# A change to a kernel

A Trainium2 kernel in raw Bass. Each change is traced through the code before it is run; then its result is given, and at the end why.

## The inputs

From the reference program:

~~~python
kernel_name = 'mk_decoder_postln_d1_seqx_r4_000eb5'
~~~

The reference program's inputs, by name, type and shape:

~~~text
x: float32 [1, 2048, 256]
ctx_1024: float32 [1, 1601, 256]
L0_attn_Wq: float32 [256, 512]
L0_attn_Wk: float32 [256, 512]
L0_attn_Wv: float32 [256, 512]
L0_attn_Wo: float32 [512, 256]
L0_attn_bo: float32 [256]
L0_xattn_Wq: float32 [256, 256]
L0_xattn_bq: float32 [256]
L0_xattn_Wk: float32 [256, 256]
L0_xattn_bk: float32 [256]
L0_xattn_Wv: float32 [256, 256]
L0_xattn_bv: float32 [256]
L0_xattn_Wo: float32 [256, 256]
L0_xattn_bo: float32 [256]
L0_ffn_gate_w: float32 [16, 256]
L0_ffn_w1: float32 [16, 128, 256]
L0_ffn_w3: float32 [16, 128, 256]
L0_ffn_w2: float32 [16, 256, 128]
L0_ffn_sw1: float32 [128, 256]
L0_ffn_sw3: float32 [128, 256]
L0_ffn_sw2: float32 [256, 128]
~~~

## The kernel

This version passes the check below. Parts that the changes do not touch are left out, as marked.

~~~python
from contextlib import ExitStack
import concourse.bass as bass
from concourse import mybir
F32 = mybir.dt.float32
BF16 = mybir.dt.bfloat16
F32R = mybir.dt.float32r
I32 = mybir.dt.int32
U32 = mybir.dt.uint32
ALU = mybir.AluOpType
ACT = mybir.ActivationFunctionType
X = mybir.AxisListType.X
XY = mybir.AxisListType.XY
P = 128
SEQ, DIM = 2048, 256
KEYS = 1601
TILES = SEQ // P
CHUNK = 512
CHUNKS = SEQ // CHUNK
TPC = CHUNK // P
DK = DIM // P
# ... lines 21 to 24 left out
C_HEADS, C_DH = 16, 16
C_SCALE = C_DH ** -0.5
GROUP = 4
GROUPS = C_HEADS // GROUP
KT = -(-KEYS // P)
LASTK = KEYS - (KT - 1) * P
VW = P // GROUP
SPLIT = 3
LEVELS = 2
SROWS = SPLIT * C_DH
MROW = P // 2 - 1
Q_LEVEL = (0, 1, 0)
K_LEVEL = (0, 0, 1)
SIDES = 2
HALF = P // SIDES
PAIRS = GROUP // SIDES
# ... lines 41 to 44 left out
PER_STEP = UNITS // KT
LEAD = KT + 2
FRONT = TILES + 8
# ... lines 48 to 54 stand in the diff
MOVE_NUM_AT = 3
INVERT_AT = 6
MOVE_DEN_AT = 7
DEN = CHUNK * GROUP // P
EXPERTS, HID, TOPK = 16, 128, 4
# ... lines 60 to 67 left out
STAGE_TILES = tuple(TPC * STAGE_OF.count(s) for s in range(STAGES))
STAGE_FIRST = tuple(TPC * STAGE_OF.index(s) for s in range(STAGES))
STAGE_HALF = tuple(n // 2 for n in STAGE_TILES)
# ... lines 71 to 109 left out
def krows(kt):
    return P if kt < KT - 1 else LASTK
def buffer(G):
    return (G + 1) % GROUPS
assert SLOT_TILES <= LISTED <= P and X_SLOTS % Y_SIGNALS == 0 and Y_SLOTS % Y_SIGNALS == 0
assert len(WORK) == TILES + SLOT_TILES and KNOWN_OWNERS % EXPERT_LOAD == 0
assert LASTK > 0 and REST * TPC <= CHUNK and UNITS == PER_STEP * KT
def decoder_layer(nc, a, out):
    with ExitStack() as ctx:
        def sb(name, shape, dt=F32):
            return ctx.enter_context(nc.sbuf_tensor(name, shape, dt))
        def sem(name):
            return ctx.enter_context(nc.semaphore(name))
# ... lines 123 to 128 left out
        zeros_d = nc.dram_tensor("zeros_d", (P, TILES * EXPERTS), F32).ap()
# ... lines 130 to 136 left out
        x_sb = x_rows[:, :, 0:DIM]
# ... lines 138 to 156 left out
        bo_row, bv_row, boc_row = rows[:, 0, :], rows[:, 1, :], rows[:, 2, :]
# ... lines 158 to 168 left out
        before = sb("before", [P, P], F32R)
# ... lines 170 to 176 left out
        KW, VALS = C_HEADS // SIDES * KEYS, KT * C_HEADS * VW
        region1 = as_written.enter_context(nc.sbuf_tensor("region1", [P, KW + VALS], F32))
# ... lines 179 to 181 left out
        region2 = as_written.enter_context(nc.sbuf_tensor("region2", [P, (3 * GROUP + 4 * PAIRS) * CHUNK], F32))
# ... lines 183 to 193 left out
        in_key_product.enter_context(nc.sbuf_tensor("place_of_ekT_and_xk", [P, EK_XK], F32))
        xT_part = in_key_product.enter_context(nc.sbuf_tensor("xT_part", [P, LEVELS, DK, SEQ], F32R))
        wk_part = in_key_product.enter_context(nc.sbuf_tensor("wk_part", [P, LEVELS, DK, S_HID], F32R))
        in_key_product.enter_context(nc.sbuf_tensor(
# ... lines 198 to 201 left out
        in_context.enter_context(nc.sbuf_tensor("place_of_ekT_and_xk_still", [P, EK_XK], F32))
# ... lines 203 to 205 left out
        w_all = for_experts.enter_context(
            nc.sbuf_tensor("w_all", [P, (EXPERTS + W_GAP) * W_PARTS, DIM], F32))
# ... lines 208 to 211 left out
        kstack = sb("kstack", [P, C_HEADS // SIDES, KEYS], F32R)
        sb("place_of_vals_and_prob", [P, VALS + 3 * GROUP * CHUNK])
        qstack = sb("qstack", [P, 4, PAIRS, CHUNK], F32R)
# ... lines 215 to 217 left out
        wq_part = in_attention.enter_context(nc.sbuf_tensor("wq_part", [P, LEVELS, DK, S_HID], F32R))
        xq_part = in_attention.enter_context(nc.sbuf_tensor("xq_part", [P, LEVELS, XQ_RING, DK, P], F32R))
# ... lines 220 to 245 left out
        over = sb("over", [P, 2 * STAGE_TILES[0], EXPERTS])
# ... lines 247 to 257 left out
        def sems(*names):
            return [sem(n) for n in names]
        ld_xT = sems(*(f"ld_xT{n}" for n in range(CHUNKS)))
        ld_wk, ld_w, ld_x, ld_ctx, ld_bias, idle_ready = sems("ld_wk", "ld_w", "ld_x", "ld_ctx", "ld_bias", "idle_ready")
        (consts_ready, zeros_ready, x_biased, kT_ready, kmax_ready, k_exp, xk_ready, xk_copied, ekT_ready,
         ek_copied, ctx_ready, ctx_copied, fold_ready, fold_copied) = sems(
            "consts_ready", "zeros_ready", "x_biased", "kT_ready", "kmax_ready", "k_exp", "xk_ready",
            "xk_copied", "ekT_ready", "ek_copied", "ctx_ready", "ctx_copied", "fold_ready", "fold_copied")
        rounded, key_split, x_split, ek_split = sems("rounded", "key_split", "x_split", "ek_split")
# ... lines 267 to 273 stand in the diff
            "b_var", "b_rstd", "x1_ready", "x1T_ready", "x1T_copied", "qp_ready", "qf_copied", "q_split")
        q_written = sems(*(f"q_written{f}" for f in range(DK)))
        q_stacked = sems(*(f"q_stacked{g}" for g in range(GROUPS)))
        (max_scores, max_read, neg_ready, max_stacked, ring_full, ring_read,
         pv_done, num_copied, num_moved, den_in, attn_ready, den_ready, den_written, den_moved, last_attn_ready, max_written, co_ready, co_read, c_var,
         c_rstd, x2_ready) = sems(
# ... lines 280 to 282 left out
        gate_centred, gate_exp, zero_ready, chosen_ready, slots_ready, order_ready, order_written, order_in = sems(
            "gate_centred", "gate_exp", "zero_ready", "chosen_ready", "slots_ready", "order_ready", "order_written",
            "order_in")
        cleared_rows, sorted_cleared, x1_biased = sems("cleared_rows", "sorted_cleared", "x1_biased")
        scattered = [sems(f"scattered{s}a", f"scattered{s}b") for s in range(STAGES)]
        ld_we = sems(*(f"ld_we{n}" for n in range(EXPERTS // 4)))
        ld_ws = sem("ld_ws")
        ld_in = sems(*(f"ld_in{n}" for n in range(X_SIGNALS)))
        y_stored = sems(*(f"y_stored{n}" for n in range(Y_SIGNALS)))
        ld_given = sems(*(f"ld_given{n}" for n in range(G_SLOTS)))
        x2T_ready, x2T_copied, logits_ready, logits_copied, rank_ready, rank_copied = sems(
            "x2T_ready", "x2T_copied", "logits_ready", "logits_copied", "rank_ready",
            "rank_copied")
        (xT_ready, xT_copied, h_ready, tanh_ready, silu_ready, act_ready, actT_ready, actT_copied,
         y_done, y_copied, shared_added, combined, d_var, d_rstd, out_ready, out_written) = sems(
# ... lines 298 to 300 left out
        num_turned, rows_divided, attn_turned, half_attn_ready = sems(
# ... lines 302 to 305 left out
        STEPS = CHUNKS * GROUPS * KT
        CHUNK_STEPS = GROUPS * KT
        def units_until(step):
            return min(CHUNKS * GROUPS * UNITS, PER_STEP * (step + 1 + LEAD))
        EXTRA = {}
        PROJ_AT = (12, 15, 18, 21)
        for c in range(CHUNKS - 1):
# ... lines 313 to 320 left out
            for at, what, which_one in jobs:
                assert first + at not in EXTRA
# ... lines 323 to 328 left out
        LAST_GROUP = KT * (CHUNKS * GROUPS - 1)
        WIDE_FROM = STEP_SLOT[LAST_GROUP]
        WIDE_RING = tuple((WIDE_FROM + k) % 3 for k in range(3)) + (4, 5, 6, 7)
        assert units_until(LAST_GROUP - 3) == CHUNKS * GROUPS * UNITS
# ... lines 333 to 340 left out
            return slot(step, GROUP)
        def unit_bank(u):
# ... lines 343 to 352 stand in the diff
        def units_at(i):
            return [2 * (i - FIRST_UNIT_AT) + n for n in range(2)] if i >= FIRST_UNIT_AT else [None, None]
        LAST = {1: (("proj", 0), ("proj", 1)), 6: (("x2T", 0), ("x2T", 1)), 7: (("logits", 0),), 11: (("rank", 0),)}
        IN_TURN = []
        for i in range(-AHEAD, len(WORK) + BEHIND):
            IN_TURN.extend(LAST.get(i, ()))
            if i + AHEAD < len(WORK):
                IN_TURN.append(("tile", i + AHEAD))
        def turn_bank(what, k):
            return bank(4 + IN_TURN.index((what, k)) % 2)
        def shared_until(i):
            return sum(kind == "shared" for kind, _ in WORK[:i])
        def experts_until(i):
            return sum(kind == "expert" for kind, _ in WORK[:i])
# ... lines 367 to 369 left out
        for i, t in COMBINE_AT.items():
# ... lines 371 to 375 left out
            else:
                i = len(WORK) - TILES + t
                assert WORK[i] == ("shared", t)
# ... lines 379 to 388 left out
        assert sum(len(rows) for rows in SORT_AT.values()) == GATE_FIRST * TOPK and max(SORT_AT) < STEPS
        LOADS_AT = {}
        for G, places in ((13, ((4, 0), (5, 1), (10, 2), (11, 3))),
                          (14, ((4, 4), (5, 5), (6, 6), (8, 7), (10, 12), (11, 13), (12, 14))),
                          (15, ((1, 15), (4, 8), (5, 9), (8, 10), (9, 11)))):
            for kt, e in places:
                LOADS_AT[KT * G + kt] = e
# ... lines 396 to 400 left out
        def unit(u):
            G, v = divmod(u, UNITS)
            if v >= TPC * PAIRS * MAIN:
                return G, v - TPC * PAIRS * MAIN, None, MAIN
            qt, rest = divmod(v, PAIRS * MAIN)
            return (G, rest // MAIN, qt, rest % MAIN)
        def stack_keys(queue, f, side):
            half = slice(C_HEADS // SIDES // DK * f, C_HEADS // SIDES // DK * (f + 1))
            for b in range(SPLIT):
                row = HALF * side + C_DH * b
                queue.dma_start(kstack[row:row + C_DH, half, :].bitcast(F32),
                                kparts_d[K_LEVEL[b], f * P:(f + 1) * P, :].rearrange("(h s d) n -> s d h n", s=SIDES, d=C_DH)[side]
                                ).then_inc((k_stacked, k_rest)[f], 16)
        @block.sync
        def _(sp):
# ... lines 416 to 420 left out
            sp.dma_start(x_sb[:, :, :], a["x"].rearrange("(t p) n -> p t n", p=P)).then_inc(ld_x, 16)
# ... lines 422 to 425 left out
            for row, name in ((bo_row, "L0_attn_bo"), (bv_row, "L0_xattn_bv"), (boc_row, "L0_xattn_bo")):
                sp.dma_start(row[:, :], a[name].rearrange("(a n) -> a n", a=1).broadcast_to([P, DIM])).then_inc(ld_bias, 16)
            sp.dma_start(bq_c[:, :], a["bq2"]).then_inc(ld_bias, 16)
            sp.dma_start(bk_c[:, :], a["bk2"]).then_inc(ld_bias, 16)
            for k in range(DK):
                sp.dma_start(gate_wT[:, k, :], a["gateT"][k * P:(k + 1) * P, :]).then_inc(ld_bias, 16)
            sp.wait_ge(zero_ready, 3)
            sp.dma_start(ones_d, ones[:, :].bitcast(F32)).then_inc(ones_written, 16)
            sp.dma_start(zeros_d, zero_gate[:, :, :].rearrange("p t e -> p (t e)")).then_inc(zeros_written, 16)
# ... lines 435 to 456 stand in the diff
                    sp.dma_start(qstack[HALF * side + SROWS:HALF * side + MROW, first:last, :, :].bitcast(F32)
                                 .rearrange("r b p n -> r (b p n)"),
                                 zeros_d.rearrange("(o a) b -> o (a b)", o=1)[:, 0:n].broadcast_to([MROW - SROWS, n])
                                 ).then_inc(q_cleared, 16)
            clear_queries(1, GROUPS)
            def stack_queries(G):
                c, g = divmod(G, GROUPS)
                if G == GROUPS - 1:
# ... lines 465 to 467 left out
                if G >= 4:
                    sp.wait_ge(ring_full, emptied(KT * (G - 3) - 1, GROUP - 1))
                for b in range(SPLIT):
                    for side in range(SIDES):
                        row = HALF * side + C_DH * b
                        sp.dma_start(
                            qstack[row:row + C_DH, buffer(G), :, :].bitcast(F32),
                            qparts_d[Q_LEVEL[b], g * GROUP * C_DH:(g + 1) * GROUP * C_DH, c * CHUNK:(c + 1) * CHUNK
                                     ].rearrange("(h s d) n -> s d h n", s=SIDES, d=C_DH)[side]
                        ).then_inc(q_stacked[g], 16)
            def stack_max(G):
                sp.wait_ge(neg_ready, G + 1)
                if G >= 2:
                    sp.wait_ge(max_stacked, 16 * SIDES * (G - 1))
                sp.dma_start(max_d[G % 2].rearrange("w (a q) -> a w q", q=VW), negT[:, G % 2, :]).then_inc(max_written, 16)
                sp.wait_ge(max_written, 16 * (G + 1))
                for side in range(SIDES):
                    row = HALF * side + MROW
                    sp.dma_start(
                        qstack[row:row + 1, buffer(G), :, :].bitcast(F32).rearrange("o p n -> o (p n)"),
                        max_d[G % 2].rearrange("(o s w) n -> o s (w n)", o=2, s=SIDES)[0:1, side]).then_inc(max_stacked, 16)
            def move_num(G):
                c, g = divmod(G, GROUPS)
                k, first = divmod(g * GROUP * C_DH, P)
# ... lines 492 to 496 left out
                sp.dma_start(den[:, G % 2, :], numT[C_DH:P:VW, :].rearrange("h (r n) -> h r n", n=DEN)
                             ).then_inc(den_in, 16)
                for h in range(GROUP):
                    sp.dma_start(num_c[first + C_DH * h:first + C_DH * (h + 1), k, :],
                                 numT[VW * h:VW * h + C_DH, :]).then_inc(num_moved, 16)
# ... lines 502 to 507 left out
            def spread_den(G):
                k, first = divmod(G % GROUPS * GROUP * C_DH, P)
                sp.wait_ge(den_written, 16 * (G + 1))
                sp.dma_start(den_c[first:first + GROUP * C_DH, k, :],
                             den_d[G % 2].rearrange("h (o n) -> h o n", o=1).broadcast_to([GROUP, C_DH, CHUNK])
                             ).then_inc(den_moved, 16)
            for c in range(CHUNKS):
                for f in range(DK):
# ... lines 516 to 518 left out
                    if c == 0:
                        sp.wait_ge(q_written[f], 16)
                        for G in range(GROUPS // DK * f, GROUPS // DK * (f + 1)):
# ... lines 522 to 527 stand in the diff
                for n, name in enumerate(("w1T", "w3T")):
                    sp.dma_start(w_all[:, place:place + DK, n * HID:(n + 1) * HID],
                                 a[name][:, e, :].rearrange("(k p) n -> p k n", p=P)).then_inc(ld_we[e // 4], 16)
                sp.dma_start(w_all[:, place + DK, :], a["w2T"][:, e, :]).then_inc(ld_we[e // 4], 16)
            def load_shared():
                for n, name in enumerate(("sw1T", "sw3T")):
# ... lines 534 to 552 left out
            def all_sorted(stage):
                for half in range(2):
                    sp.wait_ge(scattered[stage][half], 16 * TOPK * STAGE_HALF[stage])
# ... lines 556 to 587 left out
            for s in range(STEPS):
# ... lines 589 to 608 left out
                if s in LOADS_AT:
                    e = LOADS_AT[s]
                    if e < BELOW:
                        sp.wait_ge(ring_full, emptied(KT * G - 1, GROUP - 1))
                    else:
                        sp.wait_ge(pv_done, KT * (CHUNKS * GROUPS - 2))
# ... lines 615 to 617 left out
            for i in range(-X_AHEAD, len(WORK) + BEHIND):
# ... lines 619 to 624 left out
                for t in NORMED_AT.get(i - 1, ()):
# ... lines 626 to 635 left out
        def _(pool):
# ... lines 637 to 641 left out
            pool.memset(context, 0.0).then_inc(zeros_ready, 1)
# ... lines 643 to 662 left out
            for t in range(0, TILES, TPC):
                some = slice(t, t + TPC)
# ... lines 665 to 682 stand in the diff
                pool.tensor_tensor(rstd[:, at:at + w], var_eps[:, at:at + w], half_neg[:, 0:w],
                                   ALU.pow).then_inc(done, 1)
            def mark(stage, half, j):
                n = STAGE_HALF[stage]
                at = STAGE_FIRST[stage] + half * n
                if j >= 1:
                    pool.wait_ge(scattered[stage][half], 16 * j * n)
# ... lines 690 to 692 left out
            def scatter(stage, half, t, j):
                row = last_rows[:, j, t - GATE_FIRST, :] if stage == STAGES - 1 else x_rows[:, t, :]
                pool.indirect_dma_start(out=sorted_d[:, :],
                                        out_offset=bass.IndirectOffsetOnAxis(ap=slots[:, t, j:j + 1], axis=0),
                                        in_=row, in_offset=None).then_inc(scattered[stage][half], 16)
# ... lines 698 to 701 left out
            def copy_last_rows(j):
                pool.wait_ge(x2_ready, TILES)
                link(pool.tensor_copy(last_rows[:, j, :, 0:DIM], x_sb[:, GATE_FIRST:TILES, :]))
            def sort_row(stage, j, t):
                half, first = divmod(t, STAGE_HALF[stage])
# ... lines 707 to 709 left out
                if first == 0 and stage < STAGES - 1:
                    mark(stage, half, j)
                scatter(stage, half, STAGE_FIRST[stage] + t, j)
# ... lines 713 to 738 left out
            def add_value_bias(t):
                r = krows(t)
                pool.wait_ge(vc_copied, t + 1)
                pool.tensor_tensor(vals[0:r, :, t, :, 0:C_DH], vals[0:r, :, t, :, 0:C_DH],
                                   bv_row[0:r, :].rearrange("p (g h d) -> p g h d", g=GROUPS, h=GROUP),
                                   ALU.add).then_inc(vals_ready, 1)
            def split_query_tile(t):
                n = t % XQ_RING
                pool.wait_ge(rounded, ROUNDED_Q + 2 + t - XQ_RING)
                pool.tensor_tensor(xq_part[:, 1, n, :, :], xT[:, :, t * P:(t + 1) * P], xq_part[:, 0, n, :, :].bitcast(F32),
                                   ALU.subtract).then_inc(x_split, 1)
            pool.wait_ge(zeros_ready, 2)
            for i in range(FRONT):
                if XQ_RING <= i + 1 < TILES:
                    split_query_tile(i + 1)
                t = i - 4
                if 0 <= t < TILES:
                    pool.wait_ge(b_rstd, t + 1)
                    pool.tensor_scalar(x_sb[:, t, :], resid[:, t % 2, :], meanvar[:, t % TPC, 0:1],
                                       rstd[:, t % TPC:t % TPC + 1], ALU.subtract, ALU.mult).then_inc(x1_ready, 1)
                for c, f in queries_at(i - 1):
# ... lines 760 to 762 left out
                    half = slice(f * CHUNK, (f + 1) * CHUNK)
                    pool.tensor_tensor(qpart[:, 1, half], qf[:, half], qpart[:, 0, half].bitcast(F32), ALU.subtract).then_inc(q_split, 1)
                t = i - TURN_X - 1
                if 0 <= t < TILES:
                    pool.wait_ge(x1T_ready, t + 1)
# ... lines 768 to 778 stand in the diff
            def divide(c, k):
                pool.wait_ge(den_moved, 16 * (GROUPS * c + GROUPS // DK * (k + 1)))
# ... lines 781 to 784 left out
            def add_attention(c, t):
                at = TPC * c + t
                pool.wait_ge(ring_read, extra_slot("proj", (c, t)) + 1)
                pool.tensor_tensor(x_sb[:, at, :], proj[:, t, :], x_sb[:, at, :], ALU.add).then_inc(co_read, 1)
            def normalise(c):
                pool.wait_ge(c_rstd, c + 1)
                for t in range(TPC):
                    at = TPC * c + t
                    pool.tensor_scalar(x_sb[:, at, :], x_sb[:, at, :], meanvar[:, t, 0:1], rstd[:, t:t + 1],
                                       ALU.subtract, ALU.mult).then_inc(x2_ready, 1)
            for s in range(STEPS):
                c, at = divmod(s, CHUNK_STEPS)
                if at == 2 * KT + 9:
# ... lines 798 to 836 left out
        def _(act):
# ... lines 838 to 855 left out
            act.wait_ge(xk_ready, 1)
            for k in range(DK):
                act.activation(xk[:, k, :], bank(6 + k), ACT.Copy).then_inc(xk_copied, 1)
            act.wait_ge(ld_bias, 16 * 7)
            def copy_keys(f):
                act.wait_ge(kc_ready, f + 1)
                act.activation(kf[:, f, :], psum[:, 4 * f * CHUNK:4 * f * CHUNK + KEYS], ACT.Identity,
                               bias=bk_c[:, f:f + 1]).then_inc(kc_copied, 1)
            def copy_values(t):
                r = krows(t)
                act.wait_ge(vc_ready, t + 1)
                act.activation(vals[0:r, :, t, :, 0:C_DH],
                               bank(vals_bank(t))[0:r, 0:DIM].rearrange("p (g h d) -> p g h d", g=GROUPS, h=GROUP),
                               ACT.Copy).then_inc(vc_copied, 1)
            copy_keys(0)
            for i in range(FRONT):
                if i in STACKED_AT:
                    f = STACKED_AT.index(i)
                    act.wait_ge(k_written, 16 * LEVELS * (f + 1))
                    stack_keys(act, f, 1)
                for c, f in queries_at(i - 1):
                    act.wait_ge(qp_ready, DK * c + f + 1)
                    if c == 0:
                        act.wait_ge(k_written, 16 * LEVELS * DK)
                    else:
                        act.wait_ge(q_split, DK * (c - 1) + f + 1)
                        act.wait_ge(q_written[f], 16 * c)
# ... lines 883 to 892 stand in the diff
                        act.wait_ge(qn_ready, i - 1)
                    for h in range(S_HEADS):
                        head = slice(h * S_DH, (h + 1) * S_DH)
# ... lines 896 to 910 left out
                if 0 <= t < TILES:
                    act.wait_ge(qT_ready, t + 1)
# ... lines 913 to 918 stand in the diff
                    act.wait_ge(den_in, 16 * G)
                    act.wait_ge(num_moved, 16 * GROUP * G)
# ... lines 921 to 931 left out
            def copy_logits(c, half, n):
                act.wait_ge(ring_full, n + 1)
                at = TPC * c + 2 * half
# ... lines 935 to 947 left out
            def copy_attended():
                act.wait_ge(attn_turned, 1)
                act.activation(attnT[HALF:P, DK - 1, :], bank(NUM_BANK)[HALF:P, :], ACT.Copy).then_inc(last_attn_ready, 1)
# ... lines 951 to 1048 left out
        def _(pe):
# ... lines 1050 to 1053 left out
            for f, n in KEY_ORDER:
# ... lines 1055 to 1062 left out
                else:
                    pe.wait_ge(key_split, SPLIT_ORDER.index(n) + 2)
                    for k in range(DK):
                        for m, (w_level, x_level) in enumerate(PARTS):
# ... lines 1067 to 1083 left out
            for t in range(TILES + 2):
# ... lines 1085 to 1092 left out
                if t >= 2:
                    u = t - 2
                    pe.wait_ge(ek_split, u + 1)
                    pe.wait_ge(x_split, u // TPC + 1)
                    for k in range(DK):
                        for m, (x_level, e_level) in enumerate(PARTS):
# ... lines 1099 to 1101 left out
            mm.then_inc(xk_ready, 1)
# ... lines 1103 to 1116 left out
            def query(i):
                if i >= 2:
                    pe.wait_ge(q_exp, i - 1)
                pe.wait_ge(x_split, TILES // TPC + 2 + max(0, i - XQ_RING + 1))
                for k in range(DK):
                    for m, (x_level, w_level) in enumerate(PARTS):
                        mm = pe.matmul(bank(i % 2), xq_part[:, x_level, i % XQ_RING, k, :], wq_part[:, w_level, k, :],
# ... lines 1124 to 1140 stand in the diff
            cross_keys(1, 1).then_inc(kc_ready, 1)
            def max_unit(u):
                G, p, qt, n = unit(u)
                g = G % GROUPS
                if u % UNITS == 0:
# ... lines 1146 to 1154 stand in the diff
                    pe.wait_ge(max_read, u - 1)
                if u == ONE_PAIR:
                    pe.wait_ge(q_exp, TILES)
                if u == GROUPS // DK * UNITS:
                    pe.wait_ge(k_rest, 16 * SPLIT * SIDES)
                if u == UNITS:
                    pe.wait_ge(x1T_copied, TILES)
                    pe.wait_ge(qf_copied, 2 * DK * CHUNKS)
                tiles = range(TPC) if qt is None else (qt,)
                w = REST if qt is None else CHUNK
                keys = slice(KEYS - REST, KEYS) if qt is None else slice(n * CHUNK, (n + 1) * CHUNK)
                for at, t in enumerate(tiles):
                    for side in range(SIDES):
                        rows_of = slice(HALF * side, HALF * side + MROW)
                        mm = pe.matmul(bank(unit_bank(u) + side)[:, at * w:(at + 1) * w],
                                       qstack[rows_of, buffer(G), p, t * P:(t + 1) * P],
                                       kstack[rows_of, g * PAIRS + p, keys], start=True, stop=True)
                mm.then_inc(max_scores, 1)
            for i in range(FRONT):
# ... lines 1174 to 1176 left out
                if first is not None:
                    max_unit(first)
# ... lines 1179 to 1187 stand in the diff
                                       start=(f == 0), stop=(f == SF - 1))
                    mm.then_inc(y_ready, 1)
                t = i - TURN_X
                if 0 <= t < TILES:
                    pe.wait_ge(x1_ready, t + 1)
                    if t == 0:
                        pe.wait_ge(kc_copied, 2)
                    else:
                        pe.wait_ge(x1T_copied, t)
                    for k in range(DK):
                        mm = pe.transpose(bank(4)[:, k * P:(k + 1) * P], x_sb[:, t, k * P:(k + 1) * P], ident[:, :])
                    mm.then_inc(x1T_ready, 1)
                for t in vals_at(i):
                    value(t)
# ... lines 1202 to 1210 stand in the diff
                                          qnorm[:, t % 2, f * P:(f + 1) * P], ident[:, :])
                    mm.then_inc(qT_ready, 1)
# ... lines 1213 to 1222 left out
            def ring_free(n):
# ... lines 1224 to 1226 left out
                elif k >= 3:
                    pe.wait_ge(max_read, CHUNKS * GROUPS * UNITS)
                elif n >= 3:
                    pe.wait_ge(ring_read, n - 2)
            def scores(s, j):
                G, kt = divmod(s, KT)
                g, r = G % GROUPS, krows(kt)
                n = slot(s, j)
                if kt == 0 and j == 0:
                    pe.wait_ge(max_stacked, 16 * SIDES * (G + 1))
                ring_free(n)
                p, side = divmod(j, SIDES)
                rows = slice(HALF * side, HALF * side + MROW + 1)
                pe.matmul(ring(n)[0:r], kstack[rows, g * PAIRS + p, kt * P:kt * P + r],
                          qstack[rows, buffer(G), p, :], start=True, stop=True).then_inc(ring_full, 1)
            def weigh(s, half):
                G, kt = divmod(s, KT)
                g, r = G % GROUPS, krows(kt)
                q = slice(half * CHUNK // 2, (half + 1) * CHUNK // 2)
                if half == 0:
# ... lines 1247 to 1249 left out
                for j in range(GROUP):
                    mm = pe.matmul(bank(NUM_BANK)[VW * j:VW * (j + 1), q], vals[0:r, g, kt, j, :],
                                   prob[0:r, s % 3, j, q], start=(kt == 0 and half == 0), stop=(kt == KT - 1 and half == 1))
                if half == 1:
                    mm.then_inc(pv_done, 1)
            def weigh_whole(s):
                G, kt = divmod(s, KT)
# ... lines 1257 to 1260 left out
                for j in range(GROUP):
                    mm = pe.matmul(bank(NUM_BANK)[VW * j:VW * (j + 1), :], vals[0:r, g, kt, j, :],
                                   prob[0:r, s % 3, j, :], start=(kt == 0), stop=(kt == KT - 1))
# ... lines 1264 to 1278 left out
            def gate_logits(c, half, n):
                pe.wait_ge(ring_read, extra_slot("x2T", (c, 1)) + 1)
                ring_free(n)
                if c == 0:
                    pe.wait_ge(ld_bias, 16 * 7)
# ... lines 1284 to 1362 left out
            def turn_rows(i):
# ... lines 1364 to 1368 left out
                else:
                    pe.wait_ge(x2_ready, v + 1)
                    rows = x_sb[:, v, :]
# ... lines 1372 to 1420 left out
            def behind_scores(s):
                what, arg = EXTRA.get(s, (None, None))
# ... lines 1423 to 1425 left out
                elif what == "x2T":
                    turn_x2(*arg, n)
                elif what == "logits":
                    gate_logits(*arg, n)
# ... lines 1430 to 1442 stand in the diff
                    max_unit(u)
# ... lines 1444 to 1463 left out
            for i in range(-AHEAD, len(WORK) + BEHIND):
                if i == 0:
                    turn_attended()
                for what, k in LAST.get(i, ()):
# ... lines 1468 to 1470 left out
                    elif what == "x2T":
                        last_x2(k)
                    elif what == "logits":
                        last_logits()
                    elif what == "rank":
# ... lines 1476 to 1489 left out
        def _(dve):
# ... lines 1491 to 1496 left out
            def split_xT(n):
                columns = slice(n * CHUNK, (n + 1) * CHUNK)
                dve.wait_ge(rounded, SPLIT_ORDER.index(n) + 2)
# ... lines 1500 to 1505 left out
            for f in range(SF):
                for piece in range(CHUNKS):
                    dve.wait_ge(kT_ready, KEY_ORDER.index((f, piece)) + 1)
# ... lines 1509 to 1521 left out
            dve.wait_ge(zeros_ready, 1)
            for half in (0, S_DH):
                dve.tensor_copy(context[half:half + S_DH, :, half:half + S_DH],
                                bank(4)[half:half + S_DH, :].rearrange("p (f n) -> p f n", f=SF)
                                [:, :, half:half + S_DH]).then_inc(ctx_copied, 1)
# ... lines 1527 to 1531 left out
            def split_keys(f):
                dve.wait_ge(kc_copied, f + 1)
                link(dve.tensor_scalar(kpart[:, 0, f, :], kf[:, f, :], C_SCALE, None, ALU.mult))
# ... lines 1535 to 1541 stand in the diff
            qmax = [small[:, 32 * b:32 * b + S_HEADS] for b in range(2)]
            qsum = [small[:, 32 * b + 8:32 * b + 8 + S_HEADS] for b in range(2)]
# ... lines 1544 to 1546 left out
            def spread(ap):
                return ap.rearrange("p (h o) -> p h o", o=1).broadcast_to([P, S_HEADS, S_DH])
            def read_max(u):
                G, p, qt, n = unit(u)
                dve.wait_ge(max_scores, u + 1)
                both = bank(unit_bank(u), SIDES).rearrange("p (b n) -> p b n", b=SIDES)
# ... lines 1553 to 1558 left out
            for i in range(FRONT):
# ... lines 1560 to 1569 left out
                if 0 <= t < TILES:
                    dve.wait_ge(y_ready, t + 1)
                    dve.wait_ge(x_biased, t + 1)
                    if t >= 2:
                        dve.wait_ge(x1_ready, t - 1)
                    dve.tensor_tensor(resid[:, t % 2, :], bank(3)[:, 0:DIM], x_sb[:, t, :], ALU.add).then_inc(y_read, 1)
                    dve.wait_ge(y_read, t + 1)
                    norm_stats(resid[:, t % 2, :], t % TPC, None, None)
                    dve.tensor_scalar(var_eps[:, t % TPC:t % TPC + 1], meanvar[:, t % TPC, 1:2], EPS, None,
# ... lines 1579 to 1586 stand in the diff
                    link(dve.reciprocal(qrec[i % 2], qsum[i % 2]))
                    if i >= 2:
# ... lines 1589 to 1601 left out
            def divide_before_last():
                k, G = DK - 1, CHUNKS * GROUPS - 1
                dve.memset(attended[:, :, 0:HALF], 0.0)
                dve.wait_ge(den_moved, 16 * G)
                dve.wait_ge(num_moved, 16 * GROUP * G)
                dve.tensor_tensor(attnT[0:HALF, k, :], num_c[0:HALF, k, :], den_c[0:HALF, k, :], ALU.mult
                                  ).then_inc(half_attn_ready, 1)
            def divide_rows():
                by_head = bank(2).rearrange("p (t h w) -> p t h w", t=TPC, h=GROUP)
                dve.wait_ge(num_turned, 1)
                link(dve.reciprocal(share_of[:, :, :], by_head[:, :, :, C_DH]))
                dve.tensor_tensor(attended[:, :, HALF:P].rearrange("p t (h d) -> p t h d", h=GROUP), by_head[:, :, :, 0:C_DH],
                                  share_of[:, :, :].rearrange("p t (h o) -> p t h o", o=1).broadcast_to([P, TPC, GROUP, C_DH]),
                                  ALU.mult).then_inc(rows_divided, 1)
            def add_attention(c, t):
                at = TPC * c + t
                dve.wait_ge(ring_read, extra_slot("proj", (c, t)) + 1)
                dve.tensor_tensor(x_sb[:, at, :], proj[:, t, :], x_sb[:, at, :], ALU.add).then_inc(co_read, 1)
            def add_last_attention(pair):
                at = GATE_FIRST + PAIR * pair
                dve.wait_ge(co_ready, pair + 1)
                dve.tensor_tensor(x_sb[:, at:at + PAIR, :], turn_bank("proj", pair).rearrange("p (t n) -> p t n", t=PAIR),
                                  x_sb[:, at:at + PAIR, :], ALU.add).then_inc(co_read, 1)
            def attended_stats(c, t):
                at = TPC * c + t
                dve.wait_ge(co_read, GATE_FIRST + t // PAIR + 1 if c == CHUNKS - 1 else at + 1)
                norm_stats(x_sb[:, at, :], t, None, None)
            def normalise(c, rsig, done):
                dve.wait_ge(rsig, c + 1)
                for t in range(TPC):
                    dve.tensor_scalar(x_sb[:, TPC * c + t, :], x_sb[:, TPC * c + t, :], meanvar[:, t, 0:1],
# ... lines 1633 to 1635 left out
            def wide(ap, n):
                return ap.rearrange("p (t o) -> p t o", o=1).broadcast_to([P, n, EXPERTS])
# ... lines 1638 to 1873 left out
            def add_given(t):
                n = t % G_SLOTS
                half = TOPK // 2
# ... lines 1877 to 2048 left out
~~~

## The check

Each version is built for the chip and then run in the instruction-level simulator with its race detector on. The run must end, and the outputs must be finite and agree with the reference within bounds. A version can fail by a data race, a semaphore race, a deadlock, NaN or inf, wrong values, a read of memory that it has not written, or a refusal by the build. The simulator fills memory that was never written with NaN and refuses most reads of bytes that still belong to an earlier tile. The race detector takes semaphore waits and drains, with what follows from them, as order. Queue order serves between TensorE's matmuls and transposes, except in the row-tile case below; on another engine it does not order a compute instruction's write after an earlier compute instruction's read, whatever the distance. It also counts as data races, when nothing orders them, two engines on one PSUM bank and 32-partition quadrant, reads included; two matmuls from different row tiles of one tiling mode into one bank and quadrant; and two Pool instructions in which different Q7 cores both read or both write the same 16 partitions, the cores being counted from each operand's start partition. A wait on an engine's compute instruction covers its earlier compute instructions. Most reads of SBUF or PSUM bytes last written under another tensor's name are refused, padding included.

## Change 1, to the kernel above

~~~diff
--- before.py
+++ after.py
@@ -48,7 +48,8 @@
 TURN_Q, ATTEND, TURN_X = 1, 3, 5
 QUERIES_AT = 9
 FIRST_UNIT_AT = 13
-STACKED_AT = (3, 16)
+STACKED_AT = (5, 16)
+KEYS_SPLIT_AT = (1, 3)
 UNITS_IN_LOOP = 2 * (FRONT - FIRST_UNIT_AT)
 ONE_PAIR = 6
 STACK_MAX_AT = 11
@@ -267,7 +268,7 @@
         kc_ready, kc_copied, k_split, k_written, k_stacked, vc_ready, vc_copied, vals_ready, ones_written = sems(
             "kc_ready", "kc_copied", "k_split", "k_written", "k_stacked", "vc_ready", "vc_copied", "vals_ready",
             "ones_written")
-        zeros_written, k_cleared, q_cleared, k_rest = sems("zeros_written", "k_cleared", "q_cleared", "k_rest")
+        zeros_written, q_cleared, k_rest = sems("zeros_written", "q_cleared", "k_rest")
         (q_ready, q_max, q_exp, qn_ready, qT_ready, qT_copied, y_ready, y_read, b_var, b_rstd,
          x1_ready, x1T_ready, x1T_copied, qp_ready, qf_copied, q_split) = sems(
             "q_ready", "q_max", "q_exp", "qn_ready", "qT_ready", "qT_copied", "y_ready", "y_read",
@@ -343,10 +344,13 @@
             if u < ONE_PAIR:
                 return 6
             return (0 if u < UNITS else 4, 6)[u % 2]
+        VALUES_AT = {17: (0,), 18: (1,), 19: (2, 3), 20: (4, 5), 23: (6, 7)}
+        VALUES_BEHIND_LOOP = range(8, KT)
+        assert sorted(sum(VALUES_AT.values(), ()) + tuple(VALUES_BEHIND_LOOP)) == list(range(KT))
         def vals_bank(t):
-            return (2 if t < 5 else 6) + t % 2
+            return 2 if t < 2 else 2 + t % 2
         def vals_at(i):
-            return [t for t in (2 * i + 1, 2 * i + 2) if t < KT]
+            return VALUES_AT.get(i, ())
         def queries_at(i):
             c, f = divmod(i - QUERIES_AT, TPC)
             return [(c, f)] if 0 <= c < CHUNKS and f < DK else []
@@ -435,22 +439,19 @@
             sp.wait_ge(ones_written, 16)
             sp.wait_ge(zeros_written, 16)
             sp.wait_ge(ctx_ready, 1)
-            def clear_keys():
+            def ones_in_keys():
                 for side in range(SIDES):
                     row = HALF * side + MROW
                     sp.dma_start(kstack[row:row + 1, :, :].bitcast(F32).rearrange("o h n -> o (h n)"),
                                  ones_d.rearrange("(o a) b -> o (a b)", o=1)[:, 0:KW]).then_inc(k_stacked, 16)
-                    sp.dma_start(kstack[HALF * side + SROWS:HALF * side + MROW, :, :].bitcast(F32).rearrange("r h n -> r (h n)"),
-                                 zeros_d.rearrange("(o a) b -> o (a b)", o=1)[:, 0:KW].broadcast_to([MROW - SROWS, KW])
-                                 ).then_inc(k_cleared, 16)
             for f in range(DK):
                 sp.wait_ge(k_split, f + 1)
                 for k in range(LEVELS):
                     sp.dma_start(kparts_d[k, f * P:(f + 1) * P, :], kpart[:, k, f].bitcast(F32)).then_inc(k_written, 16)
-                sp.wait_ge(k_written, 16 * LEVELS * (f + 1))
                 if f == 0:
+                    sp.wait_ge(k_written, 16 * LEVELS)
                     stack_keys(sp, f, 0)
-                    clear_keys()
+                    ones_in_keys()
             def clear_queries(first, last):
                 n = (last - first) * PAIRS * CHUNK
                 for side in range(SIDES):
@@ -522,6 +523,7 @@
                             if G < GROUPS - 1:
                                 stack_queries(G)
                     if c == 1 and f == 0:
+                        sp.wait_ge(k_written, 16 * LEVELS * DK)
                         stack_keys(sp, 1, 0)
             def load_expert(e):
                 place = W_PARTS * (e if e < BELOW else e + W_GAP)
@@ -665,18 +667,18 @@
                 link(pool.tensor_copy(x_part[:, 0, some, :], x_sb[:, some, :]))
                 pool.tensor_tensor(x_part[:, 1, some, :], x_sb[:, some, :], x_part[:, 0, some, :].bitcast(F32),
                                    ALU.subtract).then_inc(x_split, 1)
+            pool.wait_ge(ld_bias, 16 * 7)
+            pool.wait_ge(x_split, TILES // TPC)
+            for t in range(TILES):
+                pool.tensor_tensor(x_sb[:, t, :], x_sb[:, t, :], bo_row[:, :], ALU.add).then_inc(x_biased, 1)
             pool.wait_ge(rounded, ROUNDED_Q)
             pool.tensor_tensor(wq_part[:, 1, :, :], wq_s, wq_part[:, 0, :, :].bitcast(F32), ALU.subtract).then_inc(x_split, 1)
             pool.wait_ge(rounded, ROUNDED_Q + 1)
             pool.tensor_tensor(xq_part[:, 1, :, :, :], xT[:, :, 0:XQ_RING * P].rearrange("p k (t n) -> p t k n", t=XQ_RING),
                                xq_part[:, 0, :, :, :].bitcast(F32), ALU.subtract).then_inc(x_split, 1)
-            pool.wait_ge(ld_bias, 16 * 7)
-            pool.wait_ge(xk_ready, 1)
             pool.wait_ge(ctx_ready, 1)
             link(pool.memset(negmax[:, :, :], 0.0))
             pool.memset(region1[:, KW:KW + VALS].rearrange("p (n w) -> p n w", w=VW)[:, :, C_DH:VW], 1.0).then_inc(zeros_ready, 1)
-            for t in range(TILES):
-                pool.tensor_tensor(x_sb[:, t, :], x_sb[:, t, :], bo_row[:, :], ALU.add).then_inc(x_biased, 1)
             def inverse_deviation(var, done, t, w):
                 pool.wait_ge(var, t + 1)
                 at = t % TPC if w == 1 else 0
@@ -768,11 +770,13 @@
                     pool.tensor_tensor(x_sb[:, t, :], x_sb[:, t, :], boc_row[:, :], ALU.add).then_inc(x1_biased, 1)
                 if 0 <= i - 3 < TILES:
                     inverse_deviation(b_var, b_rstd, i - 3, 1)
-                for t in (2 * i, 2 * i + 1):
-                    if t < KT:
-                        add_value_bias(t)
+                for t in vals_at(i - 1):
+                    add_value_bias(t)
+            for t in vals_at(FRONT - 1):
+                add_value_bias(t)
+            for t in VALUES_BEHIND_LOOP:
+                add_value_bias(t)
             pool.wait_ge(qf_copied, 2 * DK * CHUNKS)
-            pool.wait_ge(vc_copied, KT)
             link(pool.memset(x_in[:, :, :], 0.0))
             pool.iota(x_in[:, :, DIM:DIM + 1].bitcast(I32).rearrange("p t o -> p (t o)"), pattern=[[P, X_SLOTS]],
                       base=SEQ * TOPK, channel_multiplier=1).then_inc(cleared_rows, 2)
@@ -883,10 +887,6 @@
                     half = slice(f * CHUNK, (f + 1) * CHUNK)
                     act.activation(qpart[:, 0, half], bank(5), ACT.Identity, bias=bq_c[:, f:f + 1]).then_inc(qf_copied, 1)
                     act.activation(qf[:, half], bank(5), ACT.Identity, bias=bq_c[:, f:f + 1]).then_inc(qf_copied, 1)
-                if i == 0:
-                    copy_values(0)
-                for t in vals_at(i):
-                    copy_values(t)
                 if i < TILES:
                     act.wait_ge(q_max, i + 1)
                     if i >= 2:
@@ -913,6 +913,10 @@
                     if t >= 2:
                         act.wait_ge(y_ready, t - 1)
                     act.activation(qsT[:, t % 2, :], bank(2), ACT.Copy).then_inc(qT_copied, 1)
+                for t in vals_at(i):
+                    copy_values(t)
+            for t in VALUES_BEHIND_LOOP:
+                copy_values(t)
             def copy_num(G):
                 act.wait_ge(pv_done, KT * (G + 1))
                 if G >= 1:
@@ -1124,17 +1128,20 @@
                                        start=(k == 0 and m == 0), stop=(k == DK - 1 and m == len(PARTS) - 1))
                 mm.then_inc(q_ready, 1)
             def value(t):
-                if t >= 2:
+                if t == 0:
+                    pe.wait_ge(qT_copied, TILES)
+                elif t <= 2:
+                    pe.wait_ge(vc_copied, t)
+                else:
                     pe.wait_ge(vc_copied, t - 1)
-                if t == 5:
-                    pe.wait_ge(kc_copied, 2)
+                if t == 3:
+                    pe.wait_ge(y_read, TILES)
                 r = krows(t)
                 for k in range(DK):
                     mm = pe.matmul(bank(vals_bank(t))[0:r, 0:DIM], ctxT[:, k, t * P:t * P + r], wv_c[:, k, :],
                                    start=(k == 0), stop=(k == DK - 1))
                 mm.then_inc(vc_ready, 1)
             pe.wait_ge(kc_copied, 1)
-            value(0)
             query(0)
             pe.wait_ge(fold_copied, 1)
             cross_keys(1, 0)
@@ -1146,9 +1153,8 @@
                     pe.wait_ge(q_stacked[g], 16 * SPLIT * SIDES * (G // GROUPS + 1))
                     pe.wait_ge(q_cleared, 16 * SIDES * (1 if G < GROUPS - 1 else 2))
                 if u == 0:
-                    pe.wait_ge(vc_copied, KT)
+                    pe.wait_ge(kc_copied, 2)
                     pe.wait_ge(k_stacked, 16 * (SPLIT + 1) * SIDES)
-                    pe.wait_ge(k_cleared, 16 * SIDES)
                 elif u < ONE_PAIR:
                     pe.wait_ge(max_read, u)
                 else:
@@ -1179,9 +1185,7 @@
                 t = i - ATTEND
                 if 0 <= t < TILES:
                     pe.wait_ge(qT_copied, t + 1)
-                    if t == 0:
-                        pe.wait_ge(vc_copied, 4)
-                    else:
+                    if t >= 1:
                         pe.wait_ge(y_read, t)
                     for f in range(SF):
                         mm = pe.matmul(bank(3)[:, 0:DIM], qsT[:, t % 2, f * P:(f + 1) * P], fold[:, f, :],
@@ -1202,9 +1206,7 @@
                 t = i - TURN_Q
                 if 0 <= t < TILES:
                     pe.wait_ge(qn_ready, t + 1)
-                    if t == 0:
-                        pe.wait_ge(vc_copied, 5)
-                    else:
+                    if t >= 1:
                         pe.wait_ge(qT_copied, t)
                     for f in range(SF):
                         mm = pe.transpose(bank(2)[:, f * P:(f + 1) * P],
@@ -1430,13 +1432,17 @@
                 elif what == "rank":
                     ring_free(n)
                     ranks(arg[1], ring(n)).then_inc(ring_full, 1)
-            for u in range(UNITS_IN_LOOP, units_until(-1)):
+            for n, u in enumerate(range(UNITS_IN_LOOP, units_until(-1))):
                 max_unit(u)
-            pe.wait_ge(vals_ready, KT)
+                if n < len(VALUES_BEHIND_LOOP):
+                    value(VALUES_BEHIND_LOOP[n])
+            pe.wait_ge(vc_copied, KT)
             pe.wait_ge(y_read, TILES)
             pe.wait_ge(max_read, UNITS)
             for s in range(LAST_GROUP):
                 units = list(range(units_until(s - 1), units_until(s)))
+                if s == 2:
+                    pe.wait_ge(vals_ready, KT)
                 if s >= 2:
                     weigh(s - 2, 0)
                 for u in units[0:1]:
@@ -1535,7 +1541,6 @@
                 dve.scalar_tensor_tensor(out=kpart[:, 1, f, :], in0=kf[:, f, :], scalar=C_SCALE,
                                          in1=kpart[:, 0, f, :].bitcast(F32), op0=ALU.mult,
                                          op1=ALU.subtract).then_inc(k_split, 1)
-            split_keys(0)
             def norm_stats(r, at, last, signal):
                 link(dve.bn_stats(stats[:, at, :], r))
                 link(dve.bn_aggr(meanvar[:, at, :], stats[:, at, :]))
@@ -1579,8 +1584,8 @@
                                       ALU.add).then_inc(b_var, 1)
                 if second is not None:
                     read_max(second)
-                if i == 3:
-                    split_keys(1)
+                if i in KEYS_SPLIT_AT:
+                    split_keys(KEYS_SPLIT_AT.index(i))
                 if i < TILES:
                     dve.wait_ge(q_exp, i + 1)
                     link(dve.tensor_reduce(qsum[i % 2], heads(qexp[:, i % 2, :]), X, ALU.add))
~~~

### Trace

1. Hunks in order.
 - Constants: STACKED_AT becomes (5, 16); KEYS_SPLIT_AT = (1, 3) is new.
 - Semaphores: `k_cleared` is dropped.
 - Value schedule: VALUES_AT, VALUES_BEHIND_LOOP, `vals_bank` now on banks 2 and 3 only.
 - sync: `clear_keys` becomes `ones_in_keys`, without the zero DMA to kstack; the k_written wait moves for f == 1, to before `stack_keys(sp, 1, 0)`.
 - Pool: the x_biased loop moves up, `xk_ready` wait dropped; value biases follow `vals_at(i - 1)`; the vc_copied wait is dropped.
 - Act: copy_values moves to the end of the trip and behind the loop.
 - PE: waits of `value`, max_unit, the bank 3 product and bank 2 transpose; tail units interleaved with values; the vals_ready wait moves to s == 2.
 - DVE: split_keys(0) moves into the loop at i = 1.

2. Numbers. KT = ceil(1601/128) = 13, TILES = 16, FRONT = 24. `assert sorted(...)` sees 0..7 from the dict and 8..12 behind, so it holds. MAIN is 3 by the widths (3*512 + 65 = 1601), UNITS = 4*2*3 + 2 = 26, PER_STEP = 2, LEAD = 15. UNITS_IN_LOOP = 22 and units_until(-1) = 30, so the tail has 8 units and all 5 remaining values fit in it. Dropping `k_cleared` leaves no user: both its increment and its wait are removed.

3. kstack rows, by hand. SROWS = 3*16 = 48, HALF = 64, MROW = 63. `stack_keys` writes `kstack[row:row + C_DH, half, :]` with row = 64*side + 16*b, b = 0..2: rows 0..47 and 64..111. `ones_in_keys` writes `kstack[row:row + 1, :, :]` at rows 63 and 127. The removed DMA wrote `kstack[HALF * side + SROWS:HALF * side + MROW, :, :]`: rows 48..62 and 112..126. After the change, who writes those?

4. Who reads them? In max_unit, `rows_of = slice(HALF * side, HALF * side + MROW)` is rows 0..62 and 64..126, and `kstack[rows_of, g * PAIRS + p, keys]` is the moving operand. In scores, `rows = slice(HALF * side, HALF * side + MROW + 1)` is rows 0..63 as the stationary operand. Neither slice was narrowed. The first reader is unit 0, at i = 13, past its waits: k_stacked 16*4*2 = 128.

5. Can that first read be reached? k_stacked gets 3 DMAs from sync for f = 0 (48), 3 from Act (48) and two ones rows (32): 128. Act's part is at i = 5, after k_written 32. Sync issues f = 0's parts after k_split 1, given by DVE at i = 1 on kc_copied 1, which Act gives before its loop. Sync waits k_written 32 before f = 1's writes are issued, so no mixing of increments. k_rest and k_stacked are separate. The wait is met, and unit 0 issues.

6. Do zeros in the query rows save it? qstack rows 48..62 are cleared by the q_cleared DMAs, so finite key bytes would give zero. But the bytes count by name and state. kstack is its own `sb("kstack", ...)`, allocated after region1 and the key product tensors, over whose space it apparently lies. What lies in rows 48..62 is therefore either never written or last written under another name, and either way such a read is refused. The only printed memset near is `pool.memset(region1[:, KW:KW + VALS]...)`, which is past KW columns and in region1's name. Left-out lines at 643 to 662 and others cannot be read here; the removed DMA stood in the passing code precisely to give these rows zeros, behind ctx_ready.

7. Bank 2 for values. Value 0 at i = 17 waits `qT_copied, TILES`; the last transpose (t = 15) is issued at i = 16, so the wait is reachable. Value 1 waits vc_copied 1, value 2 vc_copied 2, all in bank 2. Value 3 in bank 3 waits vc_copied 2 and `y_read, TILES`; the last product is at i = 18 and value 3 at i = 19. From t = 4 on, vc_copied t - 1 covers value t - 2 in the same bank. No conflict with units in banks 6, 7 and 0, 1, or 4, 5 from unit 26 on.

8. Deadlock by the new copies? Act copies value 0 at the end of i = 17; PE asks for it at i = 18. In the tail, value 8 waits vc_copied 7: value 6, copied by Act at i = 23. Value 12 waits 11. Act's tail copies follow its loop with no wait on a later PE unit in the printed lines. Pool takes `vals_at(i - 1)`, with trip 23 after its loop, then 8..12. Each is issued.

9. vals_ready at s == 2: weigh(s - 2) first runs at s = 2, right after the wait. The ones columns in vals came under zeros_ready 2. The vc_copied wait before the steps keeps bank 2 free for the ring and bank 3 for the weighing. This closes.

10. The moved x_biased loop writes x_sb. x_part was made from x_sb by Pool itself, and `pool.wait_ge(x_split, TILES // TPC)` covers those reads. The xk products read by x_level, which points to x_part; the exact operand lines are left out. ctx_ready still orders the vals memset behind the products. The missing wait on xk_ready is not shown to matter.

11. `stack_keys(sp, 1, 0)` now waits k_written 64, and Act at i = 16 waits `16 * LEVELS * 2`. DVE gives k_split 2 at i = 3. Step 7's units ask k_rest only from unit 52. Sound.

12. Weighing. Scheduling changes hold in the printed lines. The one certain fault is in rows 48..62 and 112..126 of kstack: their only printed writer is gone while unit 0's matmul still reads them. It is met at the first max unit on every schedule, before any NaN reaches an output, so the forecast is a refused read of bytes not written under kstack's name. NaN ranks second, and a hidden writer in left-out lines is the only way to a pass.

Verdict before the run: it reads memory that it has not written, or goes out of bounds (chance of passing: 13 in 100).

### Result

The version failed with a data race.

~~~text
RaceCondition: Single-core race (core 0)
WRITE(qstack) without proper synchronization with prior op READ(region2) that updates k_written to 64, but this WRITE only waited on k_written >= 32. Both are SDMA packets (numbered per (queue, engine) ring, over the whole run, in the order their producers registered them): prior is packets on HWDGE queue of SP (qSPDynamicHW) engines 0,1,2,3,4,5,6,7,8,9,10,11,12,13,14,15 (#30 on engine 0); current is packets on HWDGE queue of SP (qSPDynamicHW) engines 0,1,2,3,4,5,6,7,8,9,10,11,12,13,14 (#31 on engine 0): the two DMAs spray these bytes over their engines differently (or the simulator does not k [cut]
Prior Instruction I-89 :  SP DMACopy out=[dt.float32@kparts_d_set+614784:[[1601, 128], [1, 1601]]] in=[dt.float32@region2_set+8005:[[10240, 128], [1, 1601]]] queue=qSPDynamicHW mode=Copy oob_is_err=True cce_op=AluOpType.bypass single_packet=False ant_dge_precooked=True  update:S[k_written]+=16
Current Instruction I-90 :  SP DMACopy out=[dt.float32@qstack_set+197632:[[4096, 15], [1, 3072]]] in=[dt.float32@zeros_d_set:[[0, 15], [1, 3072]]] queue=qSPDynamicHW mode=Copy oob_is_err=True cce_op=AluOpType.bypass single_packet=False ant_dge_precooked=True  update:S[q_cleared]+=16
  Fil
~~~

## Trying a fix

I-89 is sync's DMA of `kpart` level 1, f = 1, into `kparts_d`: offset 614784 = 384 * 1601. It reads `region2` and raises `k_written` to 64. I-90 is the first DMA of `clear_queries(1, GROUPS)`, writing `qstack` over that storage; sync had waited only for 32. The change set this off by moving `sp.wait_ge(k_written, 16 * LEVELS * (f + 1))` under `if f == 0`; its replacement stands after the clearing. The message is cut. A wait for 64 is needed before `clear_queries(1, GROUPS)`, which also covers the query parts stacked later. Step 3's fault would show next: no printed line writes `kstack` rows 48..62 and 112..126, which unit 0 reads. Likely nothing left out does either, so their zeros return, counted on `k_stacked`: (3 + 2) * 2 DMAs.

~~~diff
--- before.py
+++ after.py
@@ -444,5 +444,8 @@
                     row = HALF * side + MROW
                     sp.dma_start(kstack[row:row + 1, :, :].bitcast(F32).rearrange("o h n -> o (h n)"),
-                                 ones_d.rearrange("(o a) b -> o (a b)", o=1)[:, 0:KW]).then_inc(k_stacked, 16)
+                                  ones_d.rearrange("(o a) b -> o (a b)", o=1)[:, 0:KW]).then_inc(k_stacked, 16)
+                    sp.dma_start(kstack[HALF * side + SROWS:HALF * side + MROW, :, :].bitcast(F32).rearrange("r h n -> r (h n)"),
+                                 zeros_d.rearrange("(o a) b -> o (a b)", o=1)[:, 0:KW].broadcast_to([MROW - SROWS, KW])
+                                 ).then_inc(k_stacked, 16)
             for f in range(DK):
                 sp.wait_ge(k_split, f + 1)
@@ -460,4 +463,5 @@
                                  zeros_d.rearrange("(o a) b -> o (a b)", o=1)[:, 0:n].broadcast_to([MROW - SROWS, n])
                                  ).then_inc(q_cleared, 16)
+            sp.wait_ge(k_written, 16 * LEVELS * DK)
             clear_queries(1, GROUPS)
             def stack_queries(G):
@@ -1155,5 +1159,5 @@
                 if u == 0:
                     pe.wait_ge(kc_copied, 2)
-                    pe.wait_ge(k_stacked, 16 * (SPLIT + 1) * SIDES)
+                    pe.wait_ge(k_stacked, 16 * (SPLIT + 2) * SIDES)
                 elif u < ONE_PAIR:
                     pe.wait_ge(max_read, u)
~~~

Sync issued both counted pairs itself, so 64 is reachable once DVE has split the second keys at i = 3, and every later `qstack` write then follows the `kpart` reads. `k_stacked` reaches 48 + 48 + 64 = 160, exactly what unit 0 asks. The zero rows follow the same waits as the ones rows. The risk is another fault behind this early race, in the moved value products, copies or biases, whose storage is partly left out. Chance of passing: 77 in 100.

The patched version passed the check.

The run confirms that the patched version passes, though not on a chip. The wait for 64 cures the race and gives up overlap of the clearing with the second key writes; `sp.wait_ge(k_written, 16 * LEVELS * DK)` before `stack_keys(sp, 1, 0)` now adds nothing. The zero DMAs take back that part of the change. Their need rested on a guess at left-out lines, and no run tested them alone.

## Why change 1 failed

The Trainium skill's DMA page decides it: nothing orders DMAs across the 16 engines, and a full completion count means the data has landed, so the source has been read. The old wait in each turn of the `f` loop protected the clearing. By that page, engine 0 takes the clearing's first row while engine 4 reads that partition. On a chip, zeros could replace key parts on their way to `kparts_d`; not run.

The trace in hindsight. Step 11 went wrong. It checked the moved wait only against the stacking of the second keys and called it "Sound". Step 1 had noted the move, but no step asked what SP issues between the old place and the new one. The sizes of `region1`, `region2`, `kstack`, `place_of_vals_and_prob` and `qstack` suggest the overlap, if both stacks start level.

Step 12 then ranked the kstack rows first. Unit 0 also waits `pe.wait_ge(q_cleared, 16 * SIDES * (1 if G < GROUPS - 1 else 2))`, so the racing DMA comes before that matmul. "Scheduling changes hold in the printed lines" was false.

The second fault that steps 3 to 6 expected, rows 48 to 62 and 112 to 126 of kstack with no printed writer, was not reached by the failing run. The patched version writes zeros there again, so its pass does not tell whether the fault was real. Step 12 called that fault certain, which the printed lines alone do not support.

To carry over. When a wait on a DMA's completion is moved later, list every instruction that the waiting engine issues between the old and new places, with the work on other engines that those release, and compare their bytes with the DMA's source and destination, counting tensors of other names allocated over them. One queue does not order a read by one DMA before a write by the next when their rows fall on different engines.
